# A change to a kernel

A Trainium2 kernel in raw Bass. Each change is traced through the code before it is run; then its result is given, and at the end why.

## The inputs

From the reference program:

~~~python
kernel_name = 'mk_xattn_seq_d2_seqx_r4_9bab84'
~~~

The reference program's inputs, by name, type and shape:

~~~text
x: float32 [8, 256, 256]
ctx_768: float32 [8, 77, 192]
mask_BxS2_if1: int32 [8, 77]
L0_xattn_ln1_g: float32 [4, 256]
L0_xattn_ln1_b: float32 [4, 256]
L0_xattn_w_qkv: float32 [4, 256, 3072]
L0_xattn_w_sa_o: float32 [4, 1024, 256]
L0_xattn_b_sa_o: float32 [4, 256]
L0_xattn_ln2_g: float32 [4, 256]
L0_xattn_ln2_b: float32 [4, 256]
L0_xattn_w_q: float32 [4, 256, 1024]
L0_xattn_w_kv: float32 [4, 192, 2048]
L0_xattn_w_ca_o: float32 [4, 1024, 256]
L0_xattn_b_ca_o: float32 [4, 256]
L0_xattn_ln3_g: float32 [4, 256]
L0_xattn_ln3_b: float32 [4, 256]
L0_xattn_w_ff1: float32 [4, 256, 1024]
L0_xattn_b_ff1: float32 [4, 1024]
L0_xattn_w_ff2: float32 [4, 1024, 256]
L0_xattn_b_ff2: float32 [4, 256]
L1_xattn_Wq: float32 [256, 2048]
L1_xattn_Wk: float32 [192, 2048]
L1_xattn_Wv: float32 [192, 2048]
L1_xattn_Wo: float32 [2048, 256]
L1_xattn_gamma: float32 [256]
L1_xattn_beta: float32 [256]
~~~

## The kernel

This version passes the check below. Parts that the changes do not touch are left out, as marked.

~~~python
from contextlib import ExitStack
import concourse.bass as bass
from concourse import mybir
F32 = mybir.dt.float32
F32R = mybir.dt.float32r
I32 = mybir.dt.int32
ALU = mybir.AluOpType
ACT = mybir.ActivationFunctionType
AX = mybir.AxisListType
P = 128
L = 4
B = 8
S = 256
C = 256
H = 16
D = 64
KC = 77
# ... lines 18 to 22 left out
NPAIR = H // 2
CH = 1024
# ... lines 25 to 31 stand in the diff
A_V = {0: (0, 1), 1: (1, 0), 2: (1, 1), 3: (2, None), 5: (3, None), 7: (0, 0)}
A_VNTH = {0: 1, 1: 2, 2: 3, 3: 4, 5: 6, 7: 7}
# ... lines 34 to 57 left out
QK_AT = [4 * CH, 6 * CH, 7 * CH, 3 * CH]
# ... lines 59 to 68 left out
def build(nc, x, ctx_t, mask, wts, par, rows, rows_f, out):
    with ExitStack() as ctx:
        def sb(name, shape, dt=F32):
            return ctx.enter_context(nc.sbuf_tensor(name, shape, dt))
        def sem(name):
            return ctx.enter_context(nc.semaphore(name))
        w0h, w0l = sb("w0h", [P, 8 * CH], F32R), sb("w0l", [P, 8 * CH], F32R)
        w1h, w1l = sb("w1h", [P, 8 * CH], F32R), sb("w1l", [P, 8 * CH], F32R)
        staged = sb("staged", [P, CH])
# ... lines 78 to 81 left out
        prob = sb("prob", [P, 2, 512])
        with nc.sbuf_tensor("landed", [P, 6 * CH], F32) as landed:
# ... lines 84 to 90 left out
        cTh, cTl = sb("cTh", [P, 2, CW], F32R), sb("cTl", [P, 2, CW], F32R)
# ... lines 92 to 94 left out
        pn = sb("pn", [P, 4])
# ... lines 96 to 114 left out
        def f(ap):
            return ap.bitcast(F32)
        x_in = sem("x_in")
        par_in = sem("par_in")
        pn_in = sem("pn_in")
# ... lines 120 to 124 left out
        stg_in = sem("stg_in")
        w_hi = sem("w_hi")
# ... lines 127 to 133 stand in the diff
        ln_rs = sem("ln_rs")
        ln_nm = sem("ln_nm")
# ... lines 136 to 169 left out
        b_pv = sem("b_pv")
# ... lines 171 to 177 left out
        c_gl = sem("c_gl")
        c_gh = sem("c_gh")
        c_gw = sem("c_gw")
        c_f2 = sem("c_f2")
        c_xr = sem("c_xr")
        f_ms = sem("f_ms")
        f_mb0 = sem("f_mb0")
        f_ab = sem("f_ab")
        f_ah = sem("f_ah")
        f_al = sem("f_al")
        f_sc = sem("f_sc")
        f_mb = sem("f_mb")
# ... lines 190 to 196 left out
        f_pl = sem("f_pl")
# ... lines 198 to 202 left out
        f_tl = sem("f_tl")
        f_st = sem("f_st")
# ... lines 205 to 218 stand in the diff
            pe.matmul(o, wh, ml, start=False, stop=False, skip_group_check=lint)
            return pe.matmul(o, wl, mh, start=False, stop=stop, skip_group_check=lint)
        def mm2_rest(pe, o, w, m, stop, rest):
            (wh, wl), (mh, ml) = w, m
            pe.matmul(o, wh, mh, start=False, stop=False)
            if rest == "moving":
                return pe.matmul(o, wl, mh, start=False, stop=stop)
            return pe.matmul(o, wh, ml, start=False, stop=stop)
        def cols(pair, a, b):
            return pair[0][:, a:b], pair[1][:, a:b]
        W0, W1 = (w0h, w0l), (w1h, w1l)
# ... lines 230 to 265 left out
        def ln_rstd(pool, n):
            pool.wait_ge(ln_mv, n + 1)
            pool.tensor_tensor(vare[:, :], mv[:, :, 1], eps[:, :].to_broadcast([P, 2]), ALU.add).then_inc(ln_ve, 1)
            pool.wait_ge(ln_ve, n + 1)
            pool.tensor_tensor(rstd[:, :], vare[:, :], half[:, :], ALU.pow).then_inc(ln_rs, 1)
# ... lines 271 to 297 left out
        def ln_hi(act, use, free=pj_free):
# ... lines 299 to 303 left out
        def first_dst(k):
            return cols(W0, (4 + k) * CH, (5 + k) * CH)
        def split_half(pool, reg, dst, before, i):
# ... lines 307 to 309 left out
            src = staged[:, half_ * 512:(half_ + 1) * 512]
            if isinstance(dst, int):
                hi, lo = (w[:, dst + half_ * 512:dst + half_ * 512 + 512] for w in reg)
            else:
                hi, lo = (w[:, bass.ds(dst + half_ * 512, 512)] for w in reg)
# ... lines 315 to 317 left out
            if half_:
                last.then_inc(w_lo, 1)
        def split_piece(pool, reg, dst, before, i):
            n, half_ = before + i // 4, i // 2 % 2
            src = staged[:, half_ * 512:(half_ + 1) * 512]
            if isinstance(dst, int):
                hi, lo = (w[:, dst + half_ * 512:dst + half_ * 512 + 512] for w in reg)
            else:
                hi, lo = (w[:, bass.ds(dst + half_ * 512, 512)] for w in reg)
            if i % 2 == 0:
                if half_ == 0:
                    pool.wait_ge(stg_in, (n - 2) * 16)
                pool.tensor_tensor(hi, src, ones[:, :].to_broadcast([P, 512]), ALU.mult).then_inc(w_hi, 1)
                return
            pool.wait_ge(w_hi, n * 2 + half_ + 1)
            last = pool.tensor_tensor(lo, src, f(hi), ALU.subtract)
            if half_:
                last.then_inc(w_lo, 1)
        def high_half(i):
            at = 4 * CH + i * 512
            return staged[:, i % 2 * 512:i % 2 * 512 + 512], cols(W0, at, at + 512)
        def high_hi(act, l, i):
# ... lines 340 to 342 left out
            act.activation(hi, src, ACT.Copy).then_inc(w_hi, 1)
        def high_lo(pool, l, i):
            src, (hi, lo) = high_half(i)
            pool.wait_ge(w_hi, (l * PER_LAYER + PER_LAYER) * 2 + i + 1)
# ... lines 347 to 352 stand in the diff
        def low_hi(act, l, i):
            src, (hi, lo) = low_half(i)
            if i % 2 == 0:
                act.wait_ge(stg_in, (l * PER_LAYER + NA_HIGH + i // 2 - 2) * 16)
            act.activation(hi, src, ACT.Copy).then_inc(w_hi, 1)
        def low_lo(pool, l, i):
            src, (hi, lo) = low_half(i)
            pool.wait_ge(w_hi, (l * PER_LAYER + NA_HIGH) * 2 + i + 1)
            last = pool.tensor_tensor(lo, src, f(hi), ALU.subtract)
            if i % 2:
                last.then_inc(w_lo, 1)
        def a_qk_pe(pe, i, use, ln):
            pe.wait_ge(pj_free, use - 1 + GIVEN)
            pe.wait_ge(ln_hT, ln + GIVEN)
            at = QK_AT[i // 2] + (i % 2) * 512
# ... lines 368 to 373 left out
        def a_qk_act(act, i, use):
            act.wait_ge(pj_full, use)
            act.activation(qkh[:, i % 2, 0:S], pj[:, 0:S], ACT.Copy, scale=SCALE)
            act.activation(qkh[:, i % 2, S:2 * S], pj[:, S:2 * S], ACT.Copy).then_inc(pj_hi, 1)
# ... lines 378 to 401 left out
        def a_v_act(act, v, use):
            hi, lo, src = v_parts(v)
            act.wait_ge(v_full, use)
            act.activation(hi, src, ACT.Copy).then_inc(v_hi, 1)
        def a_v_dve(dve, v, use):
            hi, lo, src = v_parts(v)
            dve.wait_ge(v_hi, use)
            dve.tensor_tensor(lo, src, f(hi), ALU.subtract).then_inc(v_free, 1)
        def a_slot_pe(pe, a, s, mode, b0=None, c1=None):
            new, old = mode != "tail", (lambda k: s - k >= 0 or mode != "first")
            at = lambda k: old(k) and (new or s - k < 0)
# ... lines 413 to 429 left out
            def turn(j, k=1):
                pe.wait_ge(a_nm, N(k, j))
                if old(k + 1):
                    pe.wait_ge(a_pl, N(k + 1, j))
                for kt in range(2):
                    for q in range(2):
                        last = pe.transpose(pt[j][:, kt * S + q * P:kt * S + (q + 1) * P],
                                            prob[:, j, q * S + kt * P:q * S + (kt + 1) * P], ident[:, :])
                last.then_inc(a_tp, 1)
# ... lines 439 to 505 left out
        def a_slot_act(act, a, s, mode, b0=None):
            new, old = mode != "tail", (lambda k: s - k >= 0 or mode != "first")
            at = lambda k: old(k) and (new or s - k < 0)
            N = lambda k, j: a.heads + (s - k) * 2 + j + 1
            def hi(j):
# ... lines 511 to 516 left out
            def halves_meet(k, j):
                act.wait_ge(a_pv, N(k, j))
                src, dst = (slice(D, P), slice(0, D)) if j == 0 else (slice(0, D), slice(D, P))
# ... lines 520 to 579 left out
        def a_slot_dve(dve, a, s, mode, b, b0=None):
            new, old = mode != "tail", (lambda k: s - k >= 0 or mode != "first")
            at = lambda k: old(k) and (new or s - k < 0)
# ... lines 583 to 878 left out
        def b_slot_act(act, a, p, mode):
# ... lines 880 to 895 left out
            if old(3) and (new or p - 3 < 0):
# ... lines 897 to 899 left out
                for j in range(2):
                    src, dst = (slice(D, P), slice(0, D)) if j == 0 else (slice(0, D), slice(D, P))
# ... lines 902 to 923 left out
        def b_slot_dve(dve, a, p, mode, b):
# ... lines 925 to 931 left out
            before = (b, p - 1) if p else (b - 1, 7)
# ... lines 933 to 965 left out
        def context_to_fixed(dve, b, free, value):
            dve.wait_ge(free, value)
            for src, dst in ((cTh, cbh), (cTl, cbl)):
                last = dve.tensor_copy(dst, f(src[:, :, b * KP:(b + 1) * KP]) if isinstance(b, int)
                                       else f(src[:, :, bass.ds(b * KP, KP)]))
            last.then_inc(ctx_b, 1)
        def b_slot_pool(pool, a, p, mode, b, l):
# ... lines 973 to 980 left out
            if old(4) and (new or p - 4 < 0):
                if old(6):
                    pool.wait_ge(b_op, N(6))
                else:
                    pool.wait_ge(a_op, a.own - 5 + p)
# ... lines 986 to 994 left out
        g_raw = [prob[:, 0, 0:S], prob[:, 0, S:2 * S], prob[:, 1, 0:S], prob[:, 1, S:2 * S]]
# ... lines 996 to 1001 stand in the diff
            def project():
                mm_, i = (m - 3) % 8, (m - 3) % 4
                pe.wait_ge(c_gw, N(3))
                if mm_ == 0 and mode != "first":
                    pe.wait_ge(c_xr, a.t)
                elif mm_ == 0:
                    pe.wait_ge(b_ot, a.own * 2)
# ... lines 1009 to 1013 left out
                last.then_inc(c_f2, 1)
# ... lines 1015 to 1019 left out
            if new:
                pe.wait_ge(ln_hT, a.lns + 1 + GIVEN)
                if old(4):
                    pe.wait_ge(c_gl, N(4))
                elif m < 2:
                    pe.wait_ge(b_ex, a.own - 1 + m)
                else:
                    pe.wait_ge(b_pl, a.own - 3 + m)
# ... lines 1028 to 1032 left out
            if b0:
                b_out_pe(pe, b0, m, "tail")
            if projects and m > 0:
# ... lines 1036 to 1048 stand in the diff
            else:
# ... lines 1050 to 1068 stand in the diff
                ln_apply(dve, following(b, mode), a.lns + 1)
            if m == 5:
                if mode == "last":
                    dve.wait_ge(pn_in, a.l * 16 + 32)
                ln_raw(dve, 0 if mode == "last" else 2, a.uses + 1)
        def c_slot_dve(dve, a, m, mode, b):
# ... lines 1075 to 1090 stand in the diff
                pool.wait_ge(ln_nm, a.lns + 1)
                add_bias(pool, b, 2)
            if m == (0 if mode == "last" else 6):
# ... lines 1094 to 1099 stand in the diff
                for p in range(0 if b else begin, 8):
                    slot(a, p, "first" if b == 0 else "last" if b == B - 1 else "steady", b)
        def batches(eng, stage, l, slot, begin=0):
            def at(b):
# ... lines 1104 to 1116 left out
        KOH, PAIRC = 312, 4 * KC
        G_COLS = HF * KOH
        VO_AT = 2 * G_COLS
# ... lines 1120 to 1146 stand in the diff
                         .rearrange("p (r c) -> p r c", r=2)).then_inc(f_ms, 16)
            with sp.Fori(0, B) as b:
                sp.wait_ge(f_y, b + 1)
                sp.dma_start(out[bass.ds(b, 1), :, :].rearrange("o (q p) c -> p (o q) c", p=P), yout[:, :, :])\
                    .then_inc(out_done, 16)
            sp.wait_ge(out_done, 16 * B + 16)
        def unit_evac_act(act, u, n, dst):
            act.wait_ge(f_ab, u + 1)
            act.activation(dst[0], f1[u % 4][:, 0:n], ACT.Copy).then_inc(f_ah, 1)
        def unit_evac_dve(dve, u, n, dst):
            dve.wait_ge(f_ah, u + 1)
            dve.tensor_tensor(dst[1], f1[u % 4][:, 0:n], f(dst[0]), ALU.subtract).then_inc(f_al, 1)
        def product_dst(u):
# ... lines 1160 to 1168 stand in the diff
        def vo_dst(i):
            return [w[0:KC, VO_AT + i * 512:VO_AT + (i + 1) * 512] for w in W0]
        def halves(eng, before, slot):
            for hb in range(2):
                before(hb)
                for k in range(4):
                    slot(4 * hb, 0, k, "first")
                with eng.Fori(1, 4) as b4:
# ... lines 1177 to 1184 stand in the diff
                for c in range(2):
                    for q in range(2):
# ... lines 1187 to 1223 stand in the diff
                        pe.wait_ge(f_tl, t + 1)
                    if old(2):
                        pe.wait_ge(f_mb, N(2))
                    q, hh, m = k % 2, k // 2, k % 2
                    for c in range(2):
                        g = [w[:, c * G_COLS + hh * 4 * KOH:c * G_COLS + (hh + 1) * 4 * KOH]
                             .rearrange("p (h n) -> p h n", h=4)[:, :, span(b4 * KP, KP)] for w in W0]
                        last = mm3(pe, sc[m][:, 0:KOH],
# ... lines 1232 to 1238 stand in the diff
                        pe.wait_ge(f_pl, N(3))
                    for h in range(4):
                        last = pe.transpose(pt[m][0:KC, h * P:(h + 1) * P],
                                            prob[:, m, h * KC:(h + 1) * KC], ident[:, :])
                    last.then_inc(f_tp, 1)
                if new:
# ... lines 1245 to 1248 left out
                    m = [[w[:, 4096 + k * 1024:4096 + (k + 1) * 1024].rearrange("p (h e c) -> p h e c", h=2, e=2)
                          [:, :, e, :] for w in W1] for e in range(2)]
# ... lines 1251 to 1257 stand in the diff
                    pe.wait_ge(fv_al, t * 4 - (4 if k < 2 else 0) + 2 * hh + 2)
                    if kk == 0 and (mode != "first" or t):
# ... lines 1260 to 1267 left out
                if new and k == 2:
                    pe.wait_ge(f_tl, t + 1)
                    turn(t + 1)
            halves(pe, before, slot)
        def final_act(act):
# ... lines 1273 to 1290 stand in the diff
            def slot(t, b4, k, mode):
                new, old = mode != "tail", (lambda j: k - j >= 0 or mode != "first")
                N = lambda j: t * 4 + (k - j) + 1
                if old(1) and (new or k < 1):
                    m = (k - 1) % 2
                    act.wait_ge(f_tp, N(1))
                    if old(3):
                        act.wait_ge(f_op, N(3))
                    act.activation(pth[0:KC, m, :], pt[m][0:KC, :], ACT.Copy).then_inc(f_ph, 1)
                if not new:
                    return
                if k == 3:
                    act.wait_ge(f_sc, N(0))
                    x_hi(t + 1)
                m = k % 2
                act.wait_ge(f_nb, N(0))
                for h in range(4):
                    v = prob[:, m, h * KC:(h + 1) * KC]
                    last = act.activation(v, v, ACT.Exp, bias=nbias[:, m, h:h + 1], scale=SCALE_F,
                                          accum_out=psums[:, m, h:h + 1])
                last.then_inc(f_ex, 1)
                act.wait_ge(fv_ab, N(0))
                if mode != "first" or t:
                    act.wait_ge(f_op, t * 4 - (2 if k < 2 else 0))
                act.activation(vo_dst(k)[0], pv[k % 2][0:KC, :], ACT.Copy).then_inc(fv_ah, 1)
            halves(act, before, slot)
        def final_dve(dve):
            def x_copy(t):
                dve.tensor_copy(norm[:, :, :], xs(t)).then_inc(f_xc, 1)
            def x_lo(t):
# ... lines 1321 to 1335 stand in the diff
            dve.wait_ge(f_ms, 32)
# ... lines 1337 to 1344 stand in the diff
                N = lambda j: t * 4 + (k - j) + 1
                if old(1) and (new or k < 1):
# ... lines 1347 to 1350 left out
                    hi, lo = vo_dst((k - 1) % 4)
# ... lines 1352 to 1358 stand in the diff
                    m = k % 2
# ... lines 1360 to 1364 left out
                    dve.tensor_tensor(v, sc[m][:, 0:KOH].rearrange("p (h k) -> p h k", h=4)[:, :, 0:KC],
                                      bias, ALU.add).then_inc(f_mb, 1)
                    dve.wait_ge(f_mb, N(0))
# ... lines 1368 to 1375 left out
                if old(1) and (new or k < 1):
                    m = (k - 1) % 2
                    dve.wait_ge(f_ph, N(1))
                    dve.tensor_tensor(ptl[0:KC, m, :], pt[m][0:KC, :], f(pth[0:KC, m, :]), ALU.subtract)\
                        .then_inc(f_pl, 1)
# ... lines 1381 to 1385 left out
                if k == 2 and mode != "first":
# ... lines 1387 to 1392 left out
                    dve.memset(pace[:, :], 0.0)
# ... lines 1394 to 1407 stand in the diff
                                                        GB[:, 1, :], ALU.mult, ALU.add)
                    last.then_inc(f_y, 1)
            halves(dve, before, slot)
        def final_pool(pool):
            def slot(t, b4, k, mode):
                new, old = mode != "tail", (lambda j: k - j >= 0 or mode != "first")
                if old(1) and (new or k < 1):
                    m = (k - 1) % 2
                    v = prob[:, m, 0:PAIRC].rearrange("p (h k) -> p h k", h=4)
                    pool.wait_ge(f_rc, t * 4 + k)
# ... lines 1418 to 1425 stand in the diff
            sp.sem_inc(out_done, 16)
            xin = x.rearrange("b (q p) c -> p b q c", p=P)
            sp.dma_start(xres[:, 0:1, :, :], xin[:, 0:1, :, :]).then_inc(x_in, 16)
            sp.dma_start(staged[:, :], wts[0, :, :]).then_inc(stg_in, 16)
            sp.dma_start(landed[:, 4 * CH:5 * CH], wts[1, :, :]).then_inc(first_in[0], 16)
            for e, raw in enumerate((ctx_raw0, ctx_raw1)):
                sp.dma_start(raw, ctx_t[e, :, :]).then_inc(ctx_in, 16)
            sp.dma_start(landed[:, 5 * CH:6 * CH], wts[2, :, :]).then_inc(first_in[1], 16)
            sp.dma_start(landed[:, 3 * CH:4 * CH], wts[3, :, :]).then_inc(first_in[2], 16)
            sp.dma_start(xres[:, 1:2, :, :], xin[:, 1:2, :, :]).then_inc(x_next, 16)
            sp.wait_ge(w_lo, 1)
            sp.dma_start(staged[:, :], wts[NA_HIGH, :, :]).then_inc(stg_in, 16)
            sp.dma_start(xres[:, 2:B, :, :], xin[:, 2:B, :, :]).then_inc(x_rest, 16)
            def stage(a, b):
                with sp.Fori(a, b) as k:
                    sp.wait_ge(w_lo, k)
                    sp.dma_start(staged[:, :], wts[bass.ds(k, 1), :, :].rearrange("o p n -> p (o n)"))\
                        .then_inc(stg_in, 16)
            for l in range(L):
                base = l * PER_LAYER + NA_HIGH
                stage(base + 1, base + 13)
                for b in range(B):
                    for p in range(NPAIR):
                        k_fetch(sp, l, b, p)
                        if b % 2 and p == 6:
# ... lines 1451 to 1456 stand in the diff
        def _(pe):
            pe.wait_ge(setup_g, 2)
            ln_turn(pe, 1, 0, vb, v_full, v_free)
            pe.wait_ge(w_lo, 1)
            a_qk_pe(pe, 0, 1, 1)
            pe.wait_ge(w_lo, 2)
            a_v_pe(pe, A_V[7], 2, 1)
            for l in range(L):
# ... lines 1465 to 1472 left out
                a, c0 = At(pe, l, B, 1), At(pe, l, 0, 2)
                pe.wait_ge(w_lo, l * PER_LAYER + NA_HIGH + NA_LOW + NB + NC)
# ... lines 1475 to 1479 left out
                if l + 1 < L:
                    pe.wait_ge(w_lo, (l + 1) * PER_LAYER + NA_HIGH)
                    a_qk_pe(pe, 0, a.uses + 1, a.lns + 1)
                c_slot_pe(pe, a, 1, "tail")
                if l + 1 < L:
# ... lines 1485 to 1491 stand in the diff
            def params(l):
                act.dma_start(pk[:, :], par[l, :, 4:20])\
# ... lines 1494 to 1497 left out
            act.dma_start(pn[:, :], par[0, :, 0:4]).then_inc(pn_in, 16)
# ... lines 1499 to 1501 left out
            for k in (1, 2, 3):
# ... lines 1503 to 1509 stand in the diff
            act.activation(cTh[64:P, 1, :], f(cTl[64:P, 1, :]), ACT.Copy).then_inc(setup_g, 1)
            for l in range(L):
                if l:
                    act.wait_ge(xb, 24 * l)
# ... lines 1514 to 1520 stand in the diff
                a, c0 = At(act, l, B, 1), At(act, l, 0, 2)
                for m in range(3):
                    b_slot_act(act, a, m, "tail")
                    c_slot_act(act, c0, m, "first")
                b_batches(act, 2, l, lambda a, m, mode, b: c_slot_act(act, a, m, mode), 3)
                act.activation(warm[:, :], eps[:, :], ACT.Exp)
                if l + 1 < L:
# ... lines 1528 to 1534 stand in the diff
            dve.sem_inc(pj_free, GIVEN)
# ... lines 1536 to 1545 left out
            hi, lo = first_dst(0)
            dve.tensor_copy(hi, staged[:, :]).then_inc(w_hi, 2)
            ln_apply(dve, 0, 0)
            dve.wait_ge(w_hi, 2)
            dve.tensor_tensor(lo, staged[:, :], f(hi), ALU.subtract).then_inc(w_lo, 1)
            dve.wait_ge(pn_in, 16)
# ... lines 1552 to 1558 stand in the diff
                a, b0 = At(dve, l, B, 0), At(dve, l, 0, 1)
                a_slot_dve(dve, a, 0, "tail", B, b0)
                for p in (1, 2):
                    b_slot_dve(dve, b0, p, "first", 0)
                a_slot_dve(dve, a, 2, "tail", B)
                b_batches(dve, 1, l, lambda a, p, mode, b: b_slot_dve(dve, a, p, mode, b), 3)
# ... lines 1565 to 1572 stand in the diff
                b_slot_dve(dve, a, 5, "tail", B)
                b_batches(dve, 2, l, lambda a, m, mode, b: c_slot_dve(dve, a, m, mode, b), 5)
                a = At(dve, l, B, 2)
                if l + 1 < L:
# ... lines 1577 to 1583 stand in the diff
            pool.memset(ident[:, :], 0.0).then_inc(setup_g, 1)
# ... lines 1585 to 1593 left out
            for e, raw in enumerate((ctx_raw0, ctx_raw1)):
                last = pool.tensor_tensor(cTl[:, e, :], raw, f(cTh[:, e, :]), ALU.subtract)
            last.then_inc(setup_g, 1)
            pool.wait_ge(w_lo, 2)
# ... lines 1598 to 1604 stand in the diff
                a_slot_pool(pool, a, 0, "tail", B, l)
                b_batches(pool, 1, l, lambda a, p, mode, b: b_slot_pool(pool, a, p, mode, b, l), 0)
                a, c0 = At(pool, l, B, 1), At(pool, l, 0, 2)
                for m in range(4):
                    b_slot_pool(pool, a, m, "tail", B, l)
                    for i in ((), (0,), (1, 2), (3,))[m]:
                        c_rest_pool(pool, c0, i)
# ... lines 1612 to 1618 stand in the diff
    def tiles(w, n):
# ... lines 1620 to 1661 left out
def kernel(**inputs):
# ... lines 1663 to 1673 left out
    par = np.concatenate([column(n(m)) for i in (1, 2, 3) for m in (f"ln{i}_g", f"ln{i}_b")]
                         + [column(n("b_ff1"))], axis=2)
    par = np.concatenate([par, par[:1]])
# ... lines 1677 to 1689 left out
~~~

## The check

Each version is built for the chip and then run in the instruction-level simulator with its race detector on. The run must end, and the outputs must be finite and agree with the reference within bounds. A version can fail by a data race, a semaphore race, a deadlock, NaN or inf, wrong values, a read of memory that it has not written, or a refusal by the build. The simulator fills memory that was never written with NaN and refuses most reads of bytes that still belong to an earlier tile.

## Change 1, to the kernel above

~~~diff
--- before.py
+++ after.py
@@ -25,7 +25,7 @@
 NA_LOW, NB, NC, NA_HIGH = 4, 8, 4, 4
 PER_LAYER = NA_LOW + NB + NC + NA_HIGH
 NSTREAM = NA_HIGH + L * PER_LAYER
-NCHUNK = NSTREAM + 12
+K_HALVES = (2, 3, 4, 5)
 CW = B * KP
 QK_USES = NPAIR * B
 LAYER_USES = 2 * QK_USES + B
@@ -127,7 +127,11 @@
         w_lo = sem("w_lo")
         setup_g = sem("setup_g")
         setup_v = sem("setup_v")
-        met = sem("met")
+        k_hi = sem("k_hi")
+        k_lo = sem("k_lo")
+        f_wh = sem("f_wh")
+        f_wl = sem("f_wl")
+        f_wo = sem("f_wo")
         ln_st = sem("ln_st")
         ln_mv = sem("ln_mv")
         ln_ve = sem("ln_ve")
@@ -205,14 +209,11 @@
         f_xn = sem("f_xn")
         f_y = sem("f_y")
         out_done = sem("out_done")
-        f_in = [sem(f"f_in{i}") for i in range(8)]
+        f_in = [sem(f"f_in{i}") for i in range(12)]
         fv_ab = sem("fv_ab")
         fv_ah = sem("fv_ah")
         fv_al = sem("fv_al")
         GIVEN = 1
-        def barrier(eng, k):
-            eng.drain().then_inc(met, 1)
-            eng.wait_ge(met, 4 * k)
         def mm3(pe, o, w, m, start, stop, lint=False):
             (wh, wl), (mh, ml) = w, m
             pe.matmul(o, wh, mh, start=start, stop=False, skip_group_check=lint)
@@ -347,6 +348,19 @@
             last = pool.tensor_tensor(lo, src, f(hi), ALU.subtract)
             if i % 2:
                 last.then_inc(w_lo, 1)
+        def wk_half(i):
+            at = i % 2 * 512
+            to = 4096 + i * 512
+            return landing[i // 2][:, at:at + 512], cols(W1, to, to + 512)
+        def wk_hi(act, i):
+            src, (hi, lo) = wk_half(i)
+            if i % 2 == 0:
+                act.wait_ge(f_in[i // 2], 16)
+            act.activation(hi, src, ACT.Copy).then_inc(k_hi, 1)
+        def wk_lo(pool, i):
+            src, (hi, lo) = wk_half(i)
+            pool.wait_ge(k_hi, i + 1)
+            pool.tensor_tensor(lo, src, f(hi), ALU.subtract).then_inc(k_lo, 1)
         def low_half(i):
             at = LOW_ORDER[i // 2] * CH + i % 2 * 512
             return staged[:, i % 2 * 512:i % 2 * 512 + 512], cols(W0, at, at + 512)
@@ -996,6 +1010,8 @@
         g_hi = [pth[:, i // 2, (i % 2) * S:(i % 2 + 1) * S] for i in range(4)]
         g_lo = [ptl[:, i // 2, (i % 2) * S:(i % 2 + 1) * S] for i in range(4)]
         f1 = [sc[0], sc[1], pt[0], pt[1]]
+        def c_ends(a, mode):
+            return a.l == L - 1 and mode == "last"
         def c_slot_pe(pe, a, m, mode, b0=None):
             new, old = mode != "tail", (lambda k: m - k >= 0 or mode != "first")
             N = lambda k: a.pairs + (m - k) + 1
@@ -1036,13 +1052,13 @@
                 project()
             if b0:
                 b_proj_pe(pe, b0, m, "tail")
-            if new and m == 4:
+            if new and m == 4 and not c_ends(a, mode):
                 ln_turn(pe, a.uses + 1, a.lns + 1)
         def c_slot_act(act, a, m, mode):
             new = mode != "tail"
             N = lambda k: a.pairs + (m - k) + 1
             act.wait_ge(c_f1, N(0))
-            if m == 7:
+            if m == 7 and not c_ends(a, mode):
                 ln_hi(act, a.uses + 1)
             if m >= 4 or mode != "first":
                 act.wait_ge(c_gw, N(4))
@@ -1050,19 +1066,21 @@
                 act.wait_ge(b_tp, a.own - 1 + m // 2)
             act.activation(g_raw[m % 4], f1[m % 4][:, 0:S], ACT.Gelu, bias=pk[:, 8 + m:9 + m])\
                 .then_inc(c_gl, 1)
+            if m >= 4 or mode != "first":
+                act.wait_ge(c_f2, N(4))
+            else:
+                act.wait_ge(b_pv, a.own - 1 + m // 2)
+            act.wait_ge(c_gl, N(0))
+            act.activation(g_hi[m % 4], g_raw[m % 4], ACT.Copy).then_inc(c_gh, 1)
             if new and m == (0 if mode == "last" else 6):
                 high_hi(act, a.l, a.b)
             if mode == "last" and a.l + 1 < L and m in (5, 6):
                 low_hi(act, a.l + 1, m - 5)
-        def c_copy_dve(dve, a, m, mode):
-            N = lambda k: a.pairs + (m - k) + 1
-            dve.wait_ge(c_gl, N(0))
-            if m >= 4 or mode != "first":
-                dve.wait_ge(c_f2, N(4))
-            else:
-                dve.wait_ge(b_pv, a.own - 1 + m // 2)
-            dve.tensor_copy(g_hi[m % 4], g_raw[m % 4]).then_inc(c_gh, 1)
+            if new and a.l == L - 1 and m == 4 and a.b in K_HALVES:
+                wk_hi(act, K_HALVES.index(a.b))
         def c_norm_dve(dve, a, m, mode, b):
+            if c_ends(a, mode):
+                return
             if m == 1:
                 ln_stats(dve, following(b, mode), a.lns + 1)
             if m == 3:
@@ -1075,16 +1093,15 @@
             if m == 3 and mode != "first":
                 residual(dve, c_f2, a.pairs, c_xr, b - 1, a.biases, pv[0])
             if mode != "tail":
-                if m == 7:
+                if m == 7 and not c_ends(a, mode):
                     ln_lo(dve, a.lns + 1)
-                c_copy_dve(dve, a, m, mode)
                 c_norm_dve(dve, a, m, mode, b)
         def c_rest_pool(pool, a, m):
             N = lambda k: a.pairs + (m - k) + 1
             pool.wait_ge(c_gh, N(0))
             pool.tensor_tensor(g_lo[m % 4], g_raw[m % 4], f(g_hi[m % 4]), ALU.subtract).then_inc(c_gw, 1)
         def c_slot_pool(pool, a, m, mode, b):
-            if m == 2:
+            if m == 2 and not c_ends(a, mode):
                 ln_rstd(pool, a.lns + 1)
             c_rest_pool(pool, a, m)
             if m == 5:
@@ -1094,6 +1111,8 @@
                 high_lo(pool, a.l, b)
             if mode == "last" and a.l + 1 < L and m >= 6:
                 low_lo(pool, a.l + 1, m - 6)
+            if a.l == L - 1 and m == 4 and b in K_HALVES:
+                wk_lo(pool, K_HALVES.index(b))
         def b_batches(eng, stage, l, slot, begin):
             for b in range(B):
                 a = At(eng, l, b, stage)
@@ -1120,27 +1139,27 @@
         MB = brow[:, :, :].rearrange("p m n -> p (m n)")[:, 0:B * KC]
         GB = xres[:, B, :, :]
         yout = otr
-        landing = [landed[:, 3 * CH:4 * CH], staged[:, :], prob[:, :, :].rearrange("p m n -> p (m n)"),
-                   *(landed[:, i * CH:(i + 1) * CH] for i in (0, 1, 2, 4, 5))]
-        NLAND = len(landing)
-        FINAL_ORDER = ([("w", 0), ("w", 1), ("u", 0), ("u", 1), ("w", 2), ("u", 2), ("u", 3), ("w", 3), ("u", 4),
-                        ("u", 5), ("w", 4), ("w", 5), ("u", 6), ("u", 7), ("w", 6), ("w", 7), ("u", 8), ("u", 9),
-                        ("w", 8), ("w", 9), ("u", 10), ("u", 11), ("w", 10), ("w", 11)]
-                       + [("u", u) for u in range(12, 16)])
+        lands = [landed[:, k * CH:(k + 1) * CH] for k in range(6)]
+        landing = [lands[3], lands[2], lands[0], lands[1], staged[:, :], lands[3], lands[2],
+                   prob[:, :, :].rearrange("p m n -> p (m n)"), lands[4], lands[5], lands[0], lands[1]]
+        first_land = [None, lands[4], lands[5], lands[3]]
+        FINAL_ORDER = [("w", 2), ("u", 0), ("u", 1), ("w", 3), ("u", 2), ("w", 4), ("u", 3), ("w", 5), ("u", 4),
+                       ("u", 5), ("w", 6), ("u", 6), ("w", 7), ("u", 7), ("w", 8), ("u", 8), ("w", 9), ("u", 9),
+                       ("w", 10), ("u", 10), ("w", 11), ("u", 11), ("u", 12), ("u", 13), ("u", 14), ("u", 15)]
         def span(a, n):
             return slice(a, a + n) if isinstance(a, int) else bass.ds(a, n)
+        def wk_sync(sp):
+            sp.wait_ge(b_pv, L * QK_USES)
+            for i in range(4):
+                sp.dma_start(landing[i], wts[NSTREAM + i, :, :]).then_inc(f_in[i], 16)
         def final_sync(sp):
-            for i in range(12):
-                if i == 0:
-                    sp.wait_ge(b_pv, L * QK_USES)
-                if i == 1:
-                    sp.wait_ge(w_lo, NSTREAM)
-                if i == 2:
-                    sp.wait_ge(met, 4)
-                if i >= NLAND:
-                    sp.wait_ge(w_lo, NSTREAM + i - NLAND + 1)
-                sp.dma_start(landing[i % NLAND], wts[NSTREAM + i, :, :]).then_inc(f_in[i % NLAND], 16)
-            sp.wait_ge(w_lo, NSTREAM + 10)
+            free = {4: (w_lo, NSTREAM), 5: (k_lo, 2), 6: (k_lo, 4), 7: (c_gw, L * QK_USES), 8: (c_f2, L * QK_USES),
+                    10: (f_wl, 1), 11: (f_wl, 2)}
+            for i in range(4, 12):
+                if i in free:
+                    sp.wait_ge(*free[i])
+                sp.dma_start(landing[i], wts[NSTREAM + i, :, :]).then_inc(f_in[i], 16)
+            sp.wait_ge(f_wl, 3)
             sp.dma_start(staged[:, 0:B * KC].bitcast(I32), mask.rearrange("b k -> (b k)").partition_broadcast(P))\
                 .then_inc(f_ms, 16)
             sp.dma_start(GB, rows_f.rearrange("r c -> (r c)").partition_broadcast(P)
@@ -1160,9 +1179,13 @@
             base = 4096 * (u // 8) + (u % 8) * 512
             return cols(W1, base, base + 512)
         def chunk_dst(i):
+            if i < 4:
+                return cols(W1, 4096 + i * CH, 4096 + (i + 1) * CH)
             j = (i - 4) // 2
-            at = i * CH if i < 4 else (j * CH if i % 2 == 0 else 4096 + j * CH)
+            at = j * CH if i % 2 == 0 else 4096 + j * CH
             return cols(W0, at, at + CH)
+        def by_pool(i):
+            return i >= 4 and i % 2 == 1
         def g_dst(i):
             h, c = i // 2, i % 2
             return cols(W0, c * G_COLS + h * KOH, c * G_COLS + (h + 1) * KOH)
@@ -1177,8 +1200,8 @@
                     t = eng.snap(b4 + hb * 4)
                     for k in range(4):
                         slot(t, b4, k, "steady")
-                for k in range(4):
-                    slot(4 * hb + 4, 4, k, "tail")
+            for k in range(4):
+                slot(8, 4, k, "tail")
         def final_pe(pe):
             def turn(t):
                 pe.wait_ge(f_xc, t + 1)
@@ -1187,37 +1210,62 @@
                         last = pe.transpose(pj[:, c * S + q * P:c * S + (q + 1) * P],
                                             norm[:, q, c * P:(c + 1) * P], ident[:, :])
                 last.then_inc(f_tt, 1)
-            turn(0)
+            own = [what[1] for what in FINAL_ORDER if what[0] == "w" and not by_pool(what[1])]
             for u in range(16):
                 h, second = u % 8, u // 8
-                pe.wait_ge(w_lo, NSTREAM + (4 + 2 * (h // 2) + 2 if second else h // 2 + 1))
+                if u == 0:
+                    pe.wait_ge(w_lo, NSTREAM)
+                    pe.wait_ge(c_gl, L * QK_USES)
+                    pe.wait_ge(c_xr, L * B)
+                if second:
+                    pe.wait_ge(f_wl, own.index(4 + 2 * (h // 2)) + 1)
+                    pe.wait_ge(f_wo, h // 2 + 1)
+                elif h < 4:
+                    pe.wait_ge(k_lo, 2 * (h // 2) + 2)
+                else:
+                    pe.wait_ge(f_wl, own.index(h // 2) + 1)
                 if u >= 4:
                     pe.wait_ge(f_al, u - 3)
                 for e in range(2):
                     for dc in range(2):
                         w = h * 512 + dc * 256
-                        last = mm3(pe, f1[u % 4][:, e * 256:(e + 1) * 256],
-                                   cols(W0, w + e * P, w + (e + 1) * P), cols(W0, 4096 + w, 4096 + w + 256),
-                                   dc == 0, dc == 1)
+                        first = cols(W0, w + e * P, w + (e + 1) * P) if second \
+                            else cols(W1, 4096 + w + e * P, 4096 + w + (e + 1) * P)
+                        last = mm3(pe, f1[u % 4][:, e * 256:(e + 1) * 256], first,
+                                   cols(W0, 4096 + w, 4096 + w + 256), dc == 0, dc == 1)
+                last.then_inc(f_ab, 1)
+                if u == 11:
+                    turn(0)
+            def g_unit(hb, i):
+                u = 16 + 16 * hb + i
+                h, c = i // 2, i % 2
+                if hb and i < 4:
+                    pe.wait_ge(*((f_mb, 16), (f_mb, 16), (f_pl, 15), (f_pl, 16))[i])
+                else:
+                    pe.wait_ge(f_al, u - 3)
+                w, k = h * 512 + c * P, slice(hb * KOH, (hb + 1) * KOH)
+                mm3(pe, f1[u % 4][:, 0:KOH], cols(W1, w, w + P), (cTh[:, 0, k], cTl[:, 0, k]), True, False)
+                last = mm2_rest(pe, f1[u % 4][:, 0:KOH], cols(W1, w + 256, w + 256 + P), (cTh[:, 1, k], None),
+                                True, "moving")
                 last.then_inc(f_ab, 1)
             def before(hb):
-                if hb:
-                    pe.wait_ge(f_mb, 16)
-                    pe.wait_ge(f_pl, 16)
-                for i in range(16):
-                    u = 16 + 16 * hb + i
-                    h, c = i // 2, i % 2
-                    pe.wait_ge(f_al, u - 3)
-                    if u == 16:
-                        pe.wait_ge(f_al, 16)
-                    w, k = h * 512 + c * P, slice(hb * KOH, (hb + 1) * KOH)
-                    mm3(pe, f1[u % 4][:, 0:KOH], cols(W1, w, w + P), (cTh[:, 0, k], cTl[:, 0, k]), True, False)
-                    last = mm2_rest(pe, f1[u % 4][:, 0:KOH], cols(W1, w + 256, w + 256 + P), (cTh[:, 1, k], None),
-                                    True, "moving")
-                    last.then_inc(f_ab, 1)
+                if hb == 0:
+                    for i in range(16):
+                        g_unit(0, i)
+                else:
+                    slot(4, 4, 0, "turn")
+                    for i in (0, 1):
+                        g_unit(1, i)
+                    slot(4, 4, 0, "out")
+                    for i in (2, 3):
+                        g_unit(1, i)
+                    slot(4, 4, 1, "out")
+                    for i in range(4, 16):
+                        g_unit(1, i)
                 pe.wait_ge(f_al, 32 + 16 * hb)
             def slot(t, b4, k, mode):
-                new, old = mode != "tail", (lambda j: k - j >= 0 or mode != "first")
+                new = mode in ("first", "steady")
+                old = lambda j: k - j >= 0 or mode != "first"
                 N = lambda j: t * 4 + (k - j) + 1
                 if new:
                     if k == 0:
@@ -1232,7 +1280,7 @@
                                    (hTh[:, c, q * P:(q + 1) * P], hTl[:, c, q * P:(q + 1) * P]), g,
                                    c == 0, c == 1)
                     last.then_inc(f_sc, 1)
-                if old(1) and (new or k < 1):
+                if old(1) and (new or k < 1) and mode != "out":
                     m = (k - 1) % 2
                     pe.wait_ge(f_nm, N(1))
                     if old(3):
@@ -1251,7 +1299,7 @@
                     mm3(pe, pv[k % 2][0:KC, :], (cbh[:, 0, 0:KC], cbl[:, 0, 0:KC]), m[0], True, False)
                     last = mm2_rest(pe, pv[k % 2][0:KC, :], (cbh[:, 1, 0:KC], None), m[1], True, "stationary")
                     last.then_inc(fv_ab, 1)
-                if old(2) and (new or k < 2):
+                if old(2) and (new or k < 2) and mode != "turn":
                     kk = (k - 2) % 4
                     q, hh, m = kk % 2, kk // 2, kk % 2
                     pe.wait_ge(f_pl, N(2))
@@ -1273,18 +1321,21 @@
             def x_hi(t):
                 act.wait_ge(f_tt, t + 1)
                 act.activation(hTh[:, :, :], pj[:, :].rearrange("p (c n) -> p c n", c=2), ACT.Copy).then_inc(f_th, 1)
-            x_hi(0)
             for what, i in FINAL_ORDER:
                 if what == "u":
                     unit_evac_act(act, i, 512, product_dst(i))
+                    if i == 11:
+                        x_hi(0)
                     continue
-                act.wait_ge(f_in[i % NLAND], 16 * (i // NLAND + 1))
+                act.wait_ge(f_in[i], 16)
                 if i >= 4:
-                    act.wait_ge(f_ab, 2 * ((i - 4) // 2) + 2)
-                act.activation(chunk_dst(i)[0], landing[i % NLAND], ACT.Copy).then_inc(w_hi, 2)
+                    act.wait_ge(f_ab, 2 * ((i - 4) // 2) + 2 if by_pool(i) else 1)
+                act.activation(chunk_dst(i)[0], landing[i], ACT.Copy).then_inc(f_wh, 1)
             def before(hb):
-                act.wait_ge(f_ab, 16)
-                if hb:
+                if hb == 0:
+                    act.wait_ge(f_ab, 16)
+                else:
+                    slot(4, 4, 0, "tail")
                     act.wait_ge(f_sc, 16)
                 for i in range(16):
                     unit_evac_act(act, 16 + 16 * hb + i, KOH, g_dst(i))
@@ -1321,15 +1372,21 @@
                 dve.wait_ge(f_th, t + 1)
                 dve.tensor_tensor(hTl[:, :, :], pj[:, :].rearrange("p (c n) -> p c n", c=2), f(hTh[:, :, :]),
                                   ALU.subtract).then_inc(f_tl, 1)
-            x_copy(0)
-            x_lo(0)
+            n = 0
             for what, i in FINAL_ORDER:
                 if what == "u":
                     unit_evac_dve(dve, i, 512, product_dst(i))
+                    if i == 8:
+                        x_copy(0)
+                    if i == 11:
+                        x_lo(0)
+                    continue
+                n += 1
+                if by_pool(i):
                     continue
                 hi, lo = chunk_dst(i)
-                dve.wait_ge(w_hi, 2 * (NSTREAM + i + 1))
-                dve.tensor_tensor(lo, landing[i % NLAND], f(hi), ALU.subtract).then_inc(w_lo, 1)
+                dve.wait_ge(f_wh, n)
+                dve.tensor_tensor(lo, landing[i], f(hi), ALU.subtract).then_inc(f_wl, 1)
             zeros = prob[:, :, :].rearrange("p m n -> p (m n)")[:, 0:B * KC]
             dve.memset(MB, float("-inf")).then_inc(f_mb0, 1)
             dve.memset(zeros, 0.0).then_inc(f_mb0, 1)
@@ -1337,8 +1394,12 @@
             dve.wait_ge(f_mb0, 2)
             dve.copy_predicated(MB, staged[:, 0:B * KC].bitcast(I32), zeros).then_inc(f_mb0, 1)
             def before(hb):
+                if hb:
+                    slot(4, 4, 0, "tail")
                 for i in range(16):
                     unit_evac_dve(dve, 16 + 16 * hb + i, KOH, g_dst(i))
+                    if hb and i in (3, 7):
+                        slot(4, 4, 2 if i == 3 else 3, "tail")
                 dve.wait_ge(f_mb0, 3)
             def slot(t, b4, k, mode):
                 new, old = mode != "tail", (lambda j: k - j >= 0 or mode != "first")
@@ -1352,7 +1413,7 @@
                     dve.tensor_tensor(lo, pv[m][0:KC, :], f(hi), ALU.subtract).then_inc(fv_al, 1)
                 if new and k == 0:
                     if mode == "first" and t == 0:
-                        context_to_fixed(dve, t, w_lo, NCHUNK)
+                        context_to_fixed(dve, t, f_wl, 6)
                     else:
                         context_to_fixed(dve, t, fv_al, t * 4)
                 if new:
@@ -1394,14 +1455,14 @@
                     for q in range(2):
                         last = dve.bn_aggr(mv[:, q, :], stats[:, q, :])
                     last.then_inc(ln_mv, 1)
-                    dve.wait_ge(ln_mv, t + 24 * L + 1)
+                    dve.wait_ge(ln_mv, t + 24 * L)
                     dve.wait_ge(out_done, t * 16)
                     for q in range(2):
                         last = dve.scalar_tensor_tensor(yout[:, q, :], xs(t - 1)[:, q, :], mv[:, q, 0:1],
                                                         GB[:, 0, :], ALU.subtract, ALU.mult)
                     last.then_inc(f_xn, 1)
                 if k == 3 and mode != "first":
-                    dve.wait_ge(ln_rs, t + 24 * L + 1)
+                    dve.wait_ge(ln_rs, t + 24 * L)
                     dve.wait_ge(f_xn, t)
                     for q in range(2):
                         last = dve.scalar_tensor_tensor(yout[:, q, :], yout[:, q, :], rstd[:, q:q + 1],
@@ -1418,8 +1479,19 @@
                     pool.tensor_tensor(v, v, rsum[:, m, :].unsqueeze(2).to_broadcast([P, 4, KC]), ALU.mult)\
                         .then_inc(f_nm, 1)
                 if k == 3 and mode != "first":
-                    ln_rstd(pool, t + 24 * L)
-            halves(pool, lambda hb: None, slot)
+                    ln_rstd(pool, t + 24 * L - 1)
+            n = 0
+            for what, i in FINAL_ORDER:
+                n += what == "w"
+                if what == "w" and by_pool(i):
+                    hi, lo = chunk_dst(i)
+                    pool.wait_ge(f_wh, n)
+                    pool.tensor_tensor(lo, landing[i], f(hi), ALU.subtract).then_inc(f_wo, 1)
+            def before(hb):
+                if hb:
+                    for k in range(4):
+                        slot(4, 4, k, "tail")
+            halves(pool, before, slot)
         block = ctx.enter_context(nc.Block())
         @block.sync
         def _(sp):
@@ -1451,6 +1523,8 @@
                             k = base + 13 + b // 2
                             sp.wait_ge(w_lo, k)
                             sp.dma_start(staged[:, :], wts[k, :, :]).then_inc(stg_in, 16)
+                if l + 1 == L:
+                    wk_sync(sp)
                 stage(base + 17, min(base + 21, NSTREAM))
             final_sync(sp)
         @block.tensor
@@ -1485,7 +1559,6 @@
                     a_v_pe(pe, A_V[7], a.vuses, a.lns + 1)
                 else:
                     c_slot_pe(pe, a, 2, "tail")
-            barrier(pe, 1)
             final_pe(pe)
         @block.scalar
         def _(act):
@@ -1503,7 +1576,7 @@
                 act.wait_ge(first_in[k - 1], 16)
                 if k == 1:
                     act.wait_ge(w_hi, 2)
-                act.activation(first_dst(k)[0], landing[(None, 6, 7, 0)[k]], ACT.Copy).then_inc(w_hi, 2)
+                act.activation(first_dst(k)[0], first_land[k], ACT.Copy).then_inc(w_hi, 2)
             a_qk_act(act, 0, 1)
             a_v_act(act, A_V[7], 2)
             act.wait_ge(setup_g, 4)
@@ -1514,7 +1587,8 @@
                     act.wait_ge(c_gl, l * QK_USES)
                 params(l)
                 batches(act, 0, l, lambda a, s, mode, b: a_slot_act(act, a, s, mode))
-                act.dma_start(pn[:, :], par[l + 1, :, 0:4]).then_inc(pn_in, 16)
+                if l + 1 < L:
+                    act.dma_start(pn[:, :], par[l + 1, :, 0:4]).then_inc(pn_in, 16)
                 a, b0 = At(act, l, B, 0), At(act, l, 0, 1)
                 a_slot_act(act, a, 0, "tail", b0)
                 b_batches(act, 1, l, lambda a, p, mode, b: b_slot_act(act, a, p, mode), 1)
@@ -1528,7 +1602,6 @@
                     a = At(act, l, B, 2)
                     a_qk_act(act, 0, a.uses + 1)
                     a_v_act(act, A_V[7], a.vuses)
-            barrier(act, 1)
             final_act(act)
         @block.vector
         def _(dve):
@@ -1552,7 +1625,7 @@
             ln_raw(dve, 0, 1, vb, v_full, v_hi, v_free)
             ln_lo(dve, 0)
             dve.wait_ge(w_hi, 4)
-            dve.tensor_tensor(first_dst(1)[1], landing[6], f(first_dst(1)[0]), ALU.subtract).then_inc(w_lo, 1)
+            dve.tensor_tensor(first_dst(1)[1], first_land[1], f(first_dst(1)[0]), ALU.subtract).then_inc(w_lo, 1)
             a_qk_dve(dve, 0, 1)
             for l in range(L):
                 batches(dve, 0, l, lambda a, s, mode, b: a_slot_dve(dve, a, s, mode, b))
@@ -1565,8 +1638,6 @@
                 a, c0 = At(dve, l, B, 1), At(dve, l, 0, 2)
                 for m in range(3):
                     b_slot_dve(dve, a, m, "tail", B)
-                    for i in ((), (0,), (1, 2))[m]:
-                        c_copy_dve(dve, c0, i, "first")
                     c_norm_dve(dve, c0, m, "first", 0)
                 for m in (3, 4):
                     c_slot_dve(dve, c0, m, "first", 0)
@@ -1577,7 +1648,6 @@
                     a_qk_dve(dve, 0, a.uses + 1)
                 else:
                     c_slot_dve(dve, a, 3, "tail", B)
-            barrier(dve, 1)
             final_dve(dve)
         @block.gpsimd
         def _(pool):
@@ -1598,7 +1668,7 @@
             for k in (2, 3):
                 pool.wait_ge(w_hi, 2 * k + 2)
                 hi, lo = first_dst(k)
-                pool.tensor_tensor(lo, landing[(None, 6, 7, 0)[k]], f(hi), ALU.subtract).then_inc(w_lo, 1)
+                pool.tensor_tensor(lo, first_land[k], f(hi), ALU.subtract).then_inc(w_lo, 1)
             for l in range(L):
                 batches(pool, 0, l, lambda a, s, mode, b: a_slot_pool(pool, a, s, mode, b, l))
                 a, b0 = At(pool, l, B, 0), At(pool, l, 0, 1)
@@ -1612,7 +1682,6 @@
                     if m == 2:
                         ln_rstd(pool, c0.lns + 1)
                 b_batches(pool, 2, l, lambda a, m, mode, b: c_slot_pool(pool, a, m, mode, b), 4)
-            barrier(pool, 1)
             final_pool(pool)
 def _chunks(v):
     import numpy as np
~~~

### Trace

1. Diff, in order.
- Constants: NCHUNK goes and K_HALVES=(2,3,4,5) comes. Semaphores: met out; k_hi, k_lo, f_wh, f_wl, f_wo in; f_in grows from 8 to 12. `barrier` is removed.
- wk_half/wk_hi/wk_lo: landing[0..1] into W1 columns 4096..6143.
- c_ends; LN work skipped for the last C batch of the last layer.
- g_hi copy moves from vector to scalar.
- wk hooks at m == 4.
- Landing map, FINAL_ORDER, wk_sync, final_sync.
- chunk_dst, by_pool, `halves` tails moved into `before(1)`.
- final_pe, act, dve, pool re-ordered; LN counts lowered by one.
- Barrier calls, last pn load and c_copy calls removed; first_land replaces landing indices at setup.

2. Setup. Old landing[6], [7], [0] were landed 4, 5, 3. `first_land = [None, lands[4], lands[5], lands[3]]` gives the same for k=1,2,3. The SP loads still write those three. Unchanged.

3. g_hi on scalar. Gelu writes g_raw and increments c_gl; `act.wait_ge(c_gl, N(0))` orders the same-engine read. Overwrite of g_hi waits c_f2 N(4), or b_pv own-1+m//2 in the first four; these are the vector engine's old conditions. Pool waits c_gh. g_raw reuse waits c_gw N(4), and c_gw follows c_gh, so both readers are covered.

4. Can scalar now deadlock? For m=4, c_f2 N(4) is the projection of block 0, issued by PE no later than slot 3's end or slot 4, and it needs c_gw of block 0 from pool, which needs only earlier scalar work. For m=0 in the B tail, scalar waits b_pv own-1 (pair 6), where vector did this copy one slot later. PV of pair 6 needs its transposed halves; scalar's gelu 0 already waits for b_tp own-1, and b_slot_act(0,"tail") is issued before. PE's later C matmuls at m<2 wait only b_ex, at m=2,3 b_pl. No printed line makes PV 6 need scalar's slot 1. The B slot bodies are left out, so this is closed only as far as the print goes.

5. c_ends skips ln_stats, ln_apply, ln_raw, ln_turn, ln_hi, ln_lo and ln_rstd in (l=3, b=7). Pool at m=5 still does `pool.wait_ge(ln_nm, a.lns + 1)`. Does that hang? PE waits `ln_hT, a.lns + 1 + GIVEN` for the current batch, so lns+1 is the current LN's count, and the next LN is index lns+1, count lns+2. For b=7, l=3, lns=95: the wait is 96, already met by that batch's own LN. No hang.

6. Counts at the end: one initial LN plus 24 per layer, less the skipped one, is 96 = 24L. Final t=1 makes ln_mv 97; vector waits `t + 24 * L` = 97. Pool calls ln_rstd(96), waiting ln_mv 97, and ln_ve 97. ln_rs wait is 97. For t=8 all are 104. The last pn load's count, `a.l * 16 + 32` at l=3, was waited for only on the skipped path.

7. wk path. SP waits b_pv 256 and loads landing[0..3] = lands 3,2,0,1, on f_in[0..3]. Scalar at b=2 waits f_in[0], b=4 f_in[1]; halves 0..3 give k_hi 1..4, and pool waits i+1. The B loop is over Python b, as `high_hi(act, a.l, a.b)` shows. SP's stage(base+17,…) comes afterwards; high chunk 16 was fetched in B, so nothing before b_pv 256 needs chunk 17.
- Is W1 4096+ dead at C batch 2? C chunks 13 to 15 are fetched during B, while W1 holds eight B chunks, so by inference C sits in W0 0:4CH. B's matmuls are long past by batch 2, since scalar has waited later c_f1 values. The placement lines are left out.
- Are lands 0,1,2 dead after b_pv 256? The overlay lines are left out. The old code used lands[3] under this wait and the others after the barrier. This remains the weak spot.

8. Landing reuse. 4 = staged after w_lo NSTREAM. 5 = lands 3 after k_lo 2 (two halves of chunk 0). 6 = lands 2 after k_lo 4. 7 = prob after c_gw 256. 8,9 = lands 4,5 after c_f2 256. 10 = lands 0 after f_wl 1 (chunk 2), 11 = lands 1 after f_wl 2 (chunk 3). Each wait names the last reader of what lay there before; for the chunks, low parts follow high parts through w_hi, k_hi or f_wh.

9. Vector's `own` = [2,3,4,6,8,10], f_wl 1..6; pool has 5,7,9,11, f_wo 1..4. f_wh counts every "w", and both n counters do too: chunk 2→1, 3→2, 4→3, 5→4. PE for u=0..3 waits k_lo 2,2,4,4; u=4,5 f_wl 1; u=6,7 f_wl 2; u=8,9 f_wl 3 and f_wo 1; u=14,15 f_wl 6 and f_wo 4. All match.

10. Overwrites. Even chunks ≥4 go to W0 low with f_ab ≥ 1: PE completes in order, so C's reads are over, and u<8 now reads W1. Odd chunk 5 goes to W0 4096, waiting f_ab 2; chunk 11 f_ab 8: units 2j, 2j+1 are done. Product 8 lands in W1 4096 after f_ab 9, later than unit 0's read. Product 0 in W1 0 follows f_ab 1.

11. Removed barrier. PE u=0 waits w_lo NSTREAM, c_gl 256 (f1 readers) and c_xr 32 (residuals). Vector's `x_copy(0)` after u=8 is behind f_ab, hence behind c_xr. norm and pj last served LN in batch 6; the same chain covers norm, and the f_xc wait of `turn(0)` covers pj. DVE memset of prob follows unit 15, whose f_ab followed f_wo 4, so pool's chunk 7 read is finished. pth/ptl writes over lands 4,5 likewise follow. Mask DMA waits f_wl 3: chunk 4 has left staged. GB's load has f_ab 1, thus c_xr, behind it.

12. turn(0) after u=11 waits f_xc, given after unit 8 on vector; scalar x_hi(0) after unit 11; vector x_lo(0) after unit 11. u=12 needs f_al 9. No cycle.

13. before(1), t=4. PE "turn" waits f_nm 16; pool gives it on f_rc 16; vector's tail 0 produces low parts, waiting f_ph 16, which scalar's tail 0 gives after f_tp 16. Units 32,33 into sc[0], sc[1] wait f_mb 16; "out" 0 is op 15; units 34,35 into pt[0], pt[1] wait f_pl 15, 16; "out" 1 is op 16. Unit 36 waits f_al 33. Vector evacuates 4 units, then tail 2 (needs op 16, already reachable), then 4 more, tail 3 (ln_rs from pool's tail 3). g_dst writes wait f_sc 16, and W0 up to 4992 does not touch VO_AT=4992 onward.
- Vector tail k=1 is dropped. Printed parts do nothing there (`new or k < 1`); lines between are left out.

14. Rest: pool touches only SBUF, as its lack of a PSUM port demands (the Trainium skill, PSUM page). Each loaded chunk has its own f_in, so the DMA page's shared-semaphore danger is absent.

15. Weighing: no printed line fails. Riskiest is the DMA into lands 0..2 after only b_pv 256, whose overlay is unseen; next the earlier scalar wait on b_pv, closed by PE needing no later scalar work. Every count, reuse wait and barrier replacement checks out, so a pass is the forecast, with a data race as the main alternative.

Verdict before the run: it passes the check (chance of passing: 77 in 100).

### Result

The version passed the check. It also gave the right result on a Trainium2 chip.

## Why change 1 passed

A near version read memory that it had not written, or went out of bounds:

~~~text
RuntimeError: Attempt to read data for sbuf tensor landed (id: 16) accessed memory that's uninitialized
~~~

From that version to this one:

~~~diff
--- before.py
+++ after.py
@@ -1143,4 +1143,5 @@
         landing = [lands[3], lands[2], lands[0], lands[1], staged[:, :], lands[3], lands[2],
                    prob[:, :, :].rearrange("p m n -> p (m n)"), lands[4], lands[5], lands[0], lands[1]]
+        first_land = [None, lands[4], lands[5], lands[3]]
         FINAL_ORDER = [("w", 2), ("u", 0), ("u", 1), ("w", 3), ("u", 2), ("w", 4), ("u", 3), ("w", 5), ("u", 4),
                        ("u", 5), ("w", 6), ("u", 6), ("w", 7), ("u", 7), ("w", 8), ("u", 8), ("w", 9), ("u", 9),
@@ -1576,5 +1577,5 @@
                 if k == 1:
                     act.wait_ge(w_hi, 2)
-                act.activation(first_dst(k)[0], landing[(None, 6, 7, 0)[k]], ACT.Copy).then_inc(w_hi, 2)
+                act.activation(first_dst(k)[0], first_land[k], ACT.Copy).then_inc(w_hi, 2)
             a_qk_act(act, 0, 1)
             a_v_act(act, A_V[7], 2)
@@ -1625,5 +1626,5 @@
             ln_lo(dve, 0)
             dve.wait_ge(w_hi, 4)
-            dve.tensor_tensor(first_dst(1)[1], landing[6], f(first_dst(1)[0]), ALU.subtract).then_inc(w_lo, 1)
+            dve.tensor_tensor(first_dst(1)[1], first_land[1], f(first_dst(1)[0]), ALU.subtract).then_inc(w_lo, 1)
             a_qk_dve(dve, 0, 1)
             for l in range(L):
@@ -1668,5 +1669,5 @@
                 pool.wait_ge(w_hi, 2 * k + 2)
                 hi, lo = first_dst(k)
-                pool.tensor_tensor(lo, landing[(None, 6, 7, 0)[k]], f(hi), ALU.subtract).then_inc(w_lo, 1)
+                pool.tensor_tensor(lo, first_land[k], f(hi), ALU.subtract).then_inc(w_lo, 1)
             for l in range(L):
                 batches(pool, 0, l, lambda a, s, mode, b: a_slot_pool(pool, a, s, mode, b, l))
~~~

The change reorders `landing`, and the setup code used to index that list for chunks 1 to 3. SP still loads those chunks into `landed[:, 4 * CH:5 * CH]`, `landed[:, 5 * CH:6 * CH]` and `landed[:, 3 * CH:4 * CH]`. In the old list, indices 6, 7 and 0 named exactly those places. In the new list `landing[6]` is `lands[2]`, `landing[7]` is `prob`, and only `landing[0]` is still `lands[3]`.

The line that keeps it right is `first_land = [None, lands[4], lands[5], lands[3]]`, which the scalar, vector and pool setup reads now use.

The near version kept `landing[(None, 6, 7, 0)[k]]` and `landing[6]`. At k=1 the scalar engine waits `first_in[0]`, which reports bytes landed in block 4, and then reads block 2. The message names `landed` as uninitialized, which fits. It names no instruction. The scalar copy at k=1 is the likely reader, since the vector subtract waits `w_hi` 4, which needs that copy's increment. k=2 would have read `prob`, a different tensor.

The deciding rule is the checker's: most reads of SBUF never written are refused, this one among them. It comes from the message and the stated check. A chip run of the near version: not run.

The trace in hindsight. Step 2 decided this part: it matched the new list with the old indices 6, 7, 0 and with the three SP loads. Recounts of `own`, `f_wh`, `k_lo`, `ln_mv` 97, `f_mb` 16 and `f_pl` 15/16 hold.

Step 4 is false in "wait only b_ex": `pe.wait_ge(ln_hT, a.lns + 1 + GIVEN)` also runs for every new slot; the conclusion stands.

Step 7 rested on left-out overlay and C placement lines, step 4 on left-out B slot bodies, step 11 on unseen places of `pth`/`ptl`, and step 13 on left-out vector lines. The result shows no fault there in the simulator, and the one chip result was right, which alone does not prove the absence of a race.

To carry over. When a change reorders a list of buffer views, check every use by literal index, setup code included, against the DMA that fills those bytes. A wait on the right semaphore does not help if the read goes to another slice.
